# Sliding-window grouped-query attention and gated channel mix, each with normalisation

A Trainium2 kernel in raw Bass, and a series of changes to it. Each change is traced through the code, then its result is given.

The kernel walks 32 blocks of 128 tokens, grouped in superblocks of four, through a projection, windowed attention with a row maximum, a residual and normalisation, and a gated channel mix. The tensor engine projects each piece into PSUM; the scalar, vector and GpSimd engines split keys and queries into three bf16 parts, which are spilled to `k_dram` and `q_dram` and stacked back as 96 rows of `ks` and `qs`, so that one matmul sums six part products. The scalar engine takes exponentials, activations and normalisations, the vector engine maxima, transposes and residuals, and GpSimd masks and differences. Each engine runs its own queue, and every order across engines, PSUM banks included, comes from semaphore waits written by hand.

## The inputs

The reference program's inputs, by name, type and shape:

~~~text
L0_attn_x: float32 [1, 4096, 256]
L0_attn_Wq: float32 [256, 256]
L0_attn_bq: float32 [256]
L0_attn_Wk: float32 [256, 64]
L0_attn_bk: float32 [64]
L0_attn_Wv: float32 [256, 64]
L0_attn_bv: float32 [64]
L0_attn_Wo: float32 [256, 256]
L0_attn_bo: float32 [256]
L0_ffn_W_r: float32 [256, 256]
L0_ffn_W_k: float32 [256, 256]
L0_ffn_W_v: float32 [256, 256]
L0_ffn_mu_r: float32 [256]
L0_ffn_mu_k: float32 [256]
~~~

## The kernel

This version passes the check below. Parts that the changes do not touch are left out, as marked.

~~~python
from contextlib import ExitStack
import concourse.bass as bass
from concourse import mybir
F32 = mybir.dt.float32
BF16 = mybir.dt.bfloat16
ALU = mybir.AluOpType
ACT = mybir.ActivationFunctionType
AX_X = mybir.AxisListType.X
P = 128
HEADS = 16
GROUPS = 4
HPG = HEADS // GROUPS
WINDOW = 128
BLK = 128
SUB = 32
NSUB = BLK // SUB
TILE_KEYS = WINDOW + SUB
SB_BLKS = 4
SB = SB_BLKS * BLK
NTILE = GROUPS * NSUB
TPB = 3
NMAXB = -(-NTILE // TPB)
NSCORE = 2 * GROUPS
PARTS = 3
MPARTS = 2
Q_PART = (0, 1, 2, 0, 1, 0)
K_PART = (2, 1, 0, 1, 0, 0)
Q_RUNS = (3, 2, 1)
NREP = len(Q_PART)
VCOL = 32
MASKED = -1e30
RING = 4
EPS = 1e-5
def attention_channel_mix(nc, x_nat, x_feat, w_first, w_rest, out):
    S, D = out.shape[1], out.shape[2]
    DH = D // HEADS
    DKV = GROUPS * DH
    DC = D // P
    NBLK = S // BLK
    NSB = S // SB
    QCH = D // P
    NCH = QCH + 1
    ROWS = NREP * DH
    SCALE = float(DH) ** -0.5
    assert 2 * DKV == P and ROWS == 96 and NBLK % SB_BLKS == 0 and NSB % 2 == 0
    N_COLS = NCH + 2 * DC
    MU_COL = NCH
    assert QCH * 2 == HPG and GROUPS * SUB == BLK
    out_blk = out.rearrange("b (t p) d -> (b t) p d", p=BLK)
    q_dram = nc.dram_tensor("q_parts", [2, SB_BLKS, QCH, PARTS, P, BLK], BF16, kind="Internal").ap()
    k_dram = nc.dram_tensor("k_parts", [PARTS, DKV, S], BF16, kind="Internal").ap()
    SPILLS = 16
    Q_STACKS = 16 * len(Q_RUNS)
    STACKS = 2 * Q_STACKS
    MAX_IN = 16 * MPARTS
    with ExitStack() as ctx:
        def sb(name, shape, dt=F32):
            return ctx.enter_context(nc.sbuf_tensor(name, shape, dt))
        def bank(name, dt=F32):
            return ctx.enter_context(nc.psum_tensor(name, [P, 512], dt))
        def sem(name):
            return ctx.enter_context(nc.semaphore(name))
        ident = sb("ident", [P, P])
        ident_b = sb("ident_b", [P, P], BF16)
        edge_f = sb("edge_f", [P, 2, SUB])
        edge_mask = sb("edge_mask", [P, 2, SUB], BF16)
        first_f = sb("first_f", [P, NSUB, TILE_KEYS])
        first_mask = sb("first_mask", [P, NSUB, TILE_KEYS], BF16)
        first = sb("first", [P, N_COLS + DC * NCH * P])
        small_cols = first[:, 0:N_COLS]
        wqkv = first[:, N_COLS:].rearrange("p (c n) -> p c n", c=DC)
        rest_w = sb("rest_w", [P, D + DC * D + 3 * DC * D])
        bo_b = rest_w[:, 0:D]
        wo = rest_w[:, D:D + DC * D].rearrange("p (c n) -> p c n", c=DC)
        w_t = rest_w[:, D + DC * D:].rearrange("p (w c n) -> p w c n", w=3, c=DC)
        minus_half = sb("minus_half", [P, 2])
        edge_k = sb("edge_k", [P, GROUPS, 2 * RING * NSUB, SUB], BF16)
        warm = sb("warm", [P, 1])
        idle_rows = sb("idle_rows", [P, 512], BF16)
        x_in = sb("x_in", [P, 2, SB_BLKS, D])
        x_bo = sb("x_bo", [P, 4, D])
        x_t = sb("x_t", [P, 2, DC, SB])
        kv_proj = sb("kv_proj", [P, SB])
        rest = sb("rest", [P, NCH, SB])
        parts_k = sb("parts_k", [P, PARTS, SB], BF16)
# ... lines 86 to 181 left out
        s_relu = sem("s_relu")
        s_act_k = sem("s_act_k")
        s_v = sem("s_v")
        s_gated = sem("s_gated")
        s_out = sem("s_out")
        s_store = [sem("s_store0"), sem("s_store1")]
        def on(u):
            return 0 <= u < NBLK
        def ahead(u, first=2):
            return u % SB_BLKS == 0 and first <= u // SB_BLKS < NSB
        def of_piece(p):
            return (0, 0, BLK) if p == 0 else (0, BLK, SB) if p == 1 else (p - 1, 0, SB)
        def part(p, m, a):
            s, c0, c1 = of_piece(p)
            if m == 0:
                return by_block(parts_k[:, PARTS - 1 - a, c0:c1])
            return parts_q[:, c0 // BLK:c1 // BLK, m - 1, a]
        def by_block(ap):
            return ap.rearrange("p (j t) -> p j t", t=BLK)
        def loaded(s):
            return (s // 2 + 1) * 16
        def feat_here(p):
            return (s_xt_head, 16) if p == 0 else (s_xt[(p - 1) % 2], loaded(p - 1))
        def spilled_k(p):
            return (s_spill_k0, 16) if p == 0 else (s_spill_k, p * 16)
        def spilled_q(p):
            return (s_spill_q0, SPILLS) if p == 0 else (s_spill_q, p * SPILLS)
        def stacked(t):
            j, s = t % SB_BLKS, t // SB_BLKS
            if s == 0:
                return (s_stack_rest if j else s_stack_head, STACKS)
            return (s_stack, s * Q_STACKS) if j else (s_stack0, s * STACKS)
        def scored(t, i):
            if t == 0:
                return i // 2 + 1
            return t * NSCORE - NSCORE // 2 + i + 1
        def half_of(t):
            return range(NSCORE) if t else range(1, NSCORE, 2)
        def max_bank(t, i):
            if t % SB_BLKS in (1, 2, 3) and t:
                return (max_ps[0], max_ps[1], proj_ps)[i % 3]
            return max_ps[i % 2]
        block = ctx.enter_context(nc.Block())
        @block.sync
        def _(sp):
            def load_feat(p):
                s, c0, c1 = of_piece(p)
                if s >= 2:
                    sp.wait_ge(s_proj, (p - 1) * NCH)
                    sp.nop(nofuse=True)
                sp.dma_start(x_t[:, s % 2, :, c0:c1], x_feat[s][:, :, c0:c1]).then_inc(feat_here(p)[0], 16)
            def load_nat(s):
                if s >= 2:
                    sp.wait_ge(s_xbo, (s - 1) * SB_BLKS)
                    sp.nop(nofuse=True)
                sp.dma_start(x_in[:, s % 2], x_nat[s]).then_inc(s_x[s % 2], 16)
            def spill_q(p):
                s, c0, c1 = of_piece(p)
                sp.wait_ge(s_lo, p * NCH + NCH)
                sp.nop(nofuse=True)
                sp.dma_start(q_dram[s % 2, c0 // BLK:c1 // BLK].rearrange("j m a p t -> p (j m a) t"),
                             parts_q[:, c0 // BLK:c1 // BLK].rearrange("p j m a t -> p (j m a) t")
                             ).then_inc(spilled_q(p)[0], 16)
            def spill_k(p):
                s, c0, c1 = of_piece(p)
                sp.wait_ge(s_lo, p * NCH + 1)
                sp.nop(nofuse=True)
                sp.dma_start(k_dram[:, :, bass.ds(s * SB + c0, c1 - c0)].rearrange("a p t -> p a t"),
                             parts_k[0:DKV, :, c0:c1]).then_inc(spilled_k(p)[0], 16)
            def stack_k(p):
                s, c0, c1 = of_piece(p)
                sp.wait_ge(*spilled_k(p))
                if s >= 2:
                    sp.wait_ge(s_score, scored((s - 1) * SB_BLKS - 1, NSCORE - 1))
                sp.nop(nofuse=True)
                cols = slice(0, WINDOW + SB) if s else slice(WINDOW + c0, WINDOW + c1)
                lo = s * SB - WINDOW if s else c0
                done = s_stack0 if s else s_stack_rest if p else s_stack_head
                row = 0
                for run in Q_RUNS:
                    sp.dma_start(ks[row:row + run * DH, s % 2, :, cols],
                                 k_dram[PARTS - run:].rearrange("a (d g) t -> (a d) g t", g=GROUPS)
                                 [:, :, bass.ds(lo, cols.stop - cols.start)]).then_inc(done, 16)
                    row += run * DH
            def stack_q(p, lo, hi):
                s = of_piece(p)[0]
                sp.wait_ge(*spilled_q(p))
                if s >= 2:
                    sp.wait_ge(s_score, scored((s - 1) * SB_BLKS - 1, NSCORE - 1))
                row = 0
                for run in Q_RUNS:
                    sp.dma_start(qs[row:row + run * DH, s % 2, lo:hi].rearrange("r j (m x) g t -> r (j m) (x g t)", m=QCH),
                                 q_dram[s % 2, lo:hi, :, 0:run].rearrange("j m a (d y) t -> (a d) (j m) (y t)", d=DH)
                                 ).then_inc(stacked(s * SB_BLKS + lo)[0], 16)
                    row += run * DH
            def max_in(t):
                sp.wait_ge(s_maxrow, t + 1)
                sp.nop(nofuse=True)
                for a in range(MPARTS):
                    sp.dma_start(qs[ROWS + a:ROWS + a + 1, t // SB_BLKS % 2, t % SB_BLKS].rearrange("a h g t -> a (h g t)"),
                                 max_rows[a::MPARTS, t % 2]).then_inc(s_maxin[t % 2], 16)
            def store(t):
                sp.wait_ge(s_out, t + 1)
                sp.nop(nofuse=True)
                sp.dma_start(out_blk[t], out_t[:, t % 2]).then_inc(s_store[t % 2], 16)
            load_feat(0)
            load_feat(1)
# ... lines 289 to 299 left out
            load_nat(1)
            sp.dma_start(rest_w[:, :], w_rest).then_inc(s_restw, 16)
            max_in(1)
            load_feat(3)
# ... lines 304 to 342 left out
            for buf in range(2):
                sp.wait_ge(s_store[buf], 16 * (NBLK // 2) + 1)
                sp.nop(nofuse=True)
        @block.gpsimd
        def _(pool):
            def x_plus_bo(t):
                if t >= 4:
                    pool.wait_ge(s_y1, t - 4 + 1)
                pool.wait_ge(s_x[t // SB_BLKS % 2], loaded(t // SB_BLKS))
                if t == 0:
                    pool.wait_ge(s_restw, 16)
                nc.gpsimd.tensor_tensor(x_bo[:, t % 4], x_in[:, t // SB_BLKS % 2, t % SB_BLKS], bo_b,
                                        ALU.add).then_inc(s_xbo, 1)
            def low_part(p, m):
                s, c0, c1 = of_piece(p)
                pool.wait_ge(s_mid, p * NCH + m + 1)
                nc.gpsimd.tensor_tensor(part(p, m, 2), by_block(rest[:, m, c0:c1]), part(p, m, 1),
                                        ALU.subtract).then_inc(s_lo, 1)
            def mask(t, i):
                if t == 0 and i % 2 == 0:
                    return
                pool.wait_ge(s_exp, scored(t, i))
                pool.nop(nofuse=True)
                v = probs[:, t % 2, i].rearrange("p (h q) -> p h q", q=BLK)
                sign = 1 if i % 2 else -1
                nc.gpsimd.affine_select(out=v, in_=v, compare_op=ALU.is_ge if i % 2 else ALU.is_gt, fill=0.0,
                                        base=0, pattern=[[0, HPG], [sign, BLK]],
                                        channel_multiplier=-sign).then_inc(s_prob, 1)
            def root(t, i):
                pool.wait_ge(s_ln[i], t * 3 + 3)
                nc.gpsimd.tensor_tensor(rstd[:, i:i + 1], var[:, i:i + 1], minus_half[:, i:i + 1],
                                        ALU.pow).then_inc(s_rstd[i], 1)
                pool.wait_ge(s_rstd[i], t + 1)
                nc.gpsimd.tensor_scalar(shift[:, i:i + 1], mv[:, i, 0:1], rstd[:, i:i + 1], -1.0, ALU.mult,
                                        ALU.mult).then_inc(s_shift[i], 1)
            def difference(t):
                pool.wait_ge(s_x2t, t + 1)
                if t:
                    pool.wait_ge(s_mix, t * 4)
                if t and t % SB_BLKS == 0:
                    pool.wait_ge(s_x2p, t // SB_BLKS)
                k0 = t % SB_BLKS * BLK
                nc.gpsimd.tensor_tensor(diff[:, :, :], x2_t[:, :, k0 + 1:k0 + 1 + BLK], x2_t[:, :, k0:k0 + BLK],
                                        ALU.subtract).then_inc(s_diff, 1)
# ... lines 387 to 536 left out
        @block.scalar
        def _(act):
            def high_part(p, m):
                s, c0, c1 = of_piece(p)
                ps = head_banks[p][m] if p < 2 else proj_ps
                act.wait_ge(s_proj, p * NCH + m + 1)
                if s:
                    if m:
                        act.wait_ge(s_spill_q, (p - 1) * SPILLS)
                    else:
                        act.wait_ge(s_spill_k, (p - 1) * 16)
                    if p == 2:
                        act.wait_ge(*(spilled_q(0) if m else spilled_k(0)))
                nc.scalar.activation(part(p, m, 0), by_block(ps[:, 0:c1 - c0]), ACT.Identity,
                                     bias=small_cols[:, m:m + 1]).then_inc(s_hi, 1)
                if m == 0 and p >= 2:
                    act.wait_ge(s_vtr, p)
                    kv_copy(p, ps)
            def kv_copy(p, ps):
                s, c0, c1 = of_piece(p)
                nc.scalar.activation(kv_proj[:, c0:c1], ps[:, 0:c1 - c0], ACT.Identity,
                                     bias=small_cols[:, 0:1]).then_inc(s_pcp, 1)
            def middle_part(p, m):
                s, c0, c1 = of_piece(p)
                act.wait_ge(s_rest, p * NCH + m + 1)
                nc.scalar.copy(part(p, m, 1), by_block(rest[:, m, c0:c1])).then_inc(s_mid, 1)
                if m == 0 and p < 2:
                    kv_copy(p, head_banks[p][0])
            def edge_keys(t):
                j, s = t % SB_BLKS, t // SB_BLKS
                act.wait_ge(*stacked(t if s == 0 else s * SB_BLKS))
                if t >= RING:
                    act.wait_ge(s_maxsc, (t - RING + 2) * NMAXB)
                slot = edge_k[0:ROWS].rearrange("r g (e n b) k -> r g e n (b k)", e=2, b=NSUB)
                keys = ks[0:ROWS, s % 2, :, WINDOW + j * BLK:WINDOW + (j + 1) * BLK]
                nc.scalar.copy(slot[:, :, :, t % RING], keys.unsqueeze(2).to_broadcast([ROWS, GROUPS, 2, BLK])
                               ).then_inc(s_edge, 1)
            def exps(t, i):
                if t == 0 and i % 2 == 0:
                    return
                act.wait_ge(s_score, scored(t, i))
                if i <= 1 and t >= 2:
                    act.wait_ge(s_av, t - 1)
                nc.scalar.activation(probs[:, t % 2, i], score_ps[i % 2][:, :], ACT.Exp, scale=SCALE).then_inc(s_exp, 1)
            def first_norm(t):
                act.wait_ge(s_shift[0], t + 1)
                if t >= 3:
                    act.wait_ge(s_x2tr, t - 3 + 1)
                    act.wait_ge(s_y2, t - 3 + 1)
                nc.scalar.activation(x2[:, t % 3], y1[:, :], ACT.Identity, bias=shift[:, 0:1],
                                     scale=rstd[:, 0:1]).then_inc(s_x2, 1)
            def x2_t_copy(t):
                act.wait_ge(s_x2tr, t + 1)
                if t >= SB_BLKS:
                    act.wait_ge(s_mix, (t - 2) * 4)
                k0 = 1 + t % SB_BLKS * BLK
                nc.scalar.copy(x2_t[:, :, k0:k0 + BLK],
                               gen1[:, 0:DC * BLK].rearrange("p (c q) -> p c q", q=BLK)).then_inc(s_x2t, 1)
            def tanh(t):
                act.wait_ge(s_r, t + 1)
                if t >= 1:
                    act.wait_ge(s_gated, t - 1 + 1)
                nc.scalar.activation(tanh_r[:, t % 1], gen0[:, 0:D], ACT.Tanh, scale=0.5).then_inc(s_tanh, 1)
            def relu(t):
                act.wait_ge(s_k, t + 1)
                nc.scalar.activation(relu_k[:, :, :], gen0[:, 0:DC * BLK].rearrange("p (c q) -> p c q", q=BLK),
                                     ACT.Relu).then_inc(s_relu, 1)
            def square(t):
                act.wait_ge(s_relu, t + 1)
                if t:
                    act.wait_ge(s_v, t)
                nc.scalar.activation(act_k[:, :, :], relu_k[:, :, :], ACT.Square).then_inc(s_act_k, 1)
            def second_norm(t):
                act.wait_ge(s_shift[1], t + 1)
                if t >= 2:
                    act.wait_ge(s_store[t % 2], 16 * (t // 2) + 1)
                nc.scalar.activation(out_t[:, t % 2], y2[:, :], ACT.Identity, bias=shift[:, 1:2],
                                     scale=rstd[:, 1:2]).then_inc(s_out, 1)
            def load_first():
                act.dma_start(first[:, :], w_first).then_inc(s_first, 16)
            def warm_up():
                act.wait_ge(s_const, 1)
                nc.scalar.activation(warm[:, :], minus_half[:, 0:1], ACT.Exp)
            def stack_first():
                act.wait_ge(*spilled_q(0))
                row = 0
                for run in Q_RUNS:
                    act.dma_start(qs[row:row + run * DH, 0, 0].rearrange("r (m x) g t -> r m (x g t)", m=QCH),
                                  q_dram[0, 0, :, 0:run].rearrange("m a (d y) t -> (a d) m (y t)", d=DH)
                                  ).then_inc(s_stack_head, 16)
                    row += run * DH
            load_first()
# ... lines 629 to 792 left out
            second_norm(28)
            relu(30)
            square(30)
            second_norm(29)
            tanh(31)
            relu(31)
            square(31)
            second_norm(30)
            second_norm(31)
        @block.vector
        def _(dve):
            def rest_part(p, m):
                s, c0, c1 = of_piece(p)
                ps = head_banks[p][m] if p < 2 else proj_ps
                dve.wait_ge(s_hi, p * NCH + m + 1)
                if m == 0 and p >= 2:
                    dve.wait_ge(s_pcp, p + 1)
                if s:
                    dve.wait_ge(s_lo, p * NCH - NCH + m + 1)
                nc.vector.scalar_tensor_tensor(out=by_block(rest[:, m, c0:c1]), in0=by_block(ps[:, 0:c1 - c0]),
                                               scalar=small_cols[:, m:m + 1], in1=part(p, m, 0),
                                               op0=ALU.add, op1=ALU.subtract).then_inc(s_rest, 1)
            def val_copy(p):
                s, c0, c1 = of_piece(p)
                dve.wait_ge(s_vtr, p + 1)
                if s >= 2:
                    dve.wait_ge(s_av, s * SB_BLKS - 3)
                nc.vector.tensor_copy(vals[:, s % 2, c0 // BLK:c1 // BLK, :, 0:DH],
                                      proj_ps[:, c0:c1].rearrange("p (j x g d) -> p j x g d", x=2, g=GROUPS, d=DH)[:, :, 1]
                                      ).then_inc(s_val, 1)
            def tile_q(t):
                s, j = t // SB_BLKS, t % SB_BLKS
                if j < 2:
                    dve.wait_ge(*stacked(t))
                if t >= 2:
                    dve.wait_ge(s_maxsc, (t - 1) * NMAXB)
                nc.vector.tensor_copy(q_tiles[0:ROWS, j % 2].rearrange("r n (h q) -> r n h q", q=SUB),
                                      qs[0:ROWS, s % 2, j].rearrange("r h g (n q) -> r (g n) h q", q=SUB)
                                      ).then_inc(s_tiles, 1)
            def tile_max(t, i):
                n = min(TPB, NTILE - TPB * i)
                dve.wait_ge(s_maxsc, t * NMAXB + i + 1)
                nc.vector.tensor_reduce(neg_max[:, TPB * i:TPB * i + n],
                                        max_bank(t, i)[:, 0:n * TILE_KEYS].rearrange("p (n k) -> p n k", k=TILE_KEYS),
                                        AX_X, ALU.max, negate=True).then_inc(s_max, 1)
            def turn_max(t):
                dve.wait_ge(s_max, t * NMAXB + NMAXB)
                nc.vector.tensor_copy(max_parts[:, :, 0], neg_max[:, :]).then_inc(s_mx, 1)
                dve.wait_ge(s_mx, t * 2 + 1)
                nc.vector.tensor_tensor(max_parts[:, :, 1], neg_max[:, :], max_parts[:, :, 0], ALU.subtract).then_inc(s_mx, 1)
                dve.wait_ge(s_mx, t * 2 + 2)
                if t >= 2:
                    dve.wait_ge(s_maxin[t % 2], t // 2 * MAX_IN)
                nc.vector.transpose(max_rows[:, t % 2], max_parts[:, :, :].rearrange("p n a -> p (n a)")).then_inc(s_maxrow, 1)
            def moments(t, i, y, y_done, stats):
                dve.wait_ge(y_done, t + 1)
                nc.vector.bn_stats(stats[:, :], y[:, :]).then_inc(s_ln[i], 1)
                dve.wait_ge(s_ln[i], t * 3 + 1)
                dve.nop(nofuse=True)
                nc.vector.bn_aggr(mv[:, i], stats[:, :]).then_inc(s_ln[i], 1)
                dve.wait_ge(s_ln[i], t * 3 + 2)
                nc.vector.tensor_scalar(var[:, i:i + 1], mv[:, i, 1:2], EPS, None, ALU.add).then_inc(s_ln[i], 1)
            def token_before(t):
                if t and t % SB_BLKS == 0:
                    dve.wait_ge(s_x2t, t)
                    nc.vector.tensor_copy(x2_t[:, :, 0:1], x2_t[:, :, SB:SB + 1]).then_inc(s_x2p, 1)
            def mixed(t, w):
                dve.wait_ge(s_diff, t + 1)
                if t:
                    dve.wait_ge(s_k if w else s_r, t)
                k0 = t % SB_BLKS * BLK
                for c in range(DC):
# ... lines 865 to 868 left out
            def gate(t):
                dve.wait_ge(s_v, t + 1)
                dve.wait_ge(s_tanh, t + 1)
                nc.vector.scalar_tensor_tensor(out=gated[:, :], in0=tanh_r[:, t % 1], scalar=1.0,
                                               in1=gen0[:, 0:D], op0=ALU.add, op1=ALU.mult).then_inc(s_gated, 1)
            def second_residual(t):
                dve.wait_ge(s_gated, t + 1)
                dve.wait_ge(s_x2, t + 1)
                if t:
                    dve.wait_ge(s_out, t)
                nc.vector.scalar_tensor_tensor(out=y2[:, :], in0=gated[:, :], scalar=0.5,
                                               in1=x2[:, t % 3], op0=ALU.mult, op1=ALU.add).then_inc(s_y2, 1)
            def second_moments(t):
                moments(t, 1, y2, s_y2, stats2)
            def turn_out(t):
                dve.wait_ge(s_av, t + 1)
                nc.vector.transpose(att_q[:, :, :].rearrange("p b v -> p (b v)"), av_ps[:, :]).then_inc(s_att_q, 1)
            def normalise(t):
                dve.wait_ge(s_att_q, t + 1)
                nc.vector.reciprocal(recip[:, :].unsqueeze(2), att_q[:, :, DH:DH + 1]).then_inc(s_recip, 1)
                dve.wait_ge(s_recip, t + 1)
                nc.vector.tensor_tensor(att[:, :, :, :].rearrange("p n h d -> p h n d"),
                                        att_q[:, :, 0:DH].rearrange("p (h n) d -> p h n d", n=NSUB),
                                        recip[:, :].rearrange("p (h n) -> p h n", n=NSUB).unsqueeze(3)
                                        .to_broadcast([P, HPG, NSUB, DH]), ALU.mult).then_inc(s_att, 1)
            def turn_in(t):
                dve.wait_ge(s_att, t + 1)
                if t:
                    dve.wait_ge(s_wo_ps, t)
                nc.vector.transpose(att_c[:, :, :].rearrange("p c (n q) -> p n c q", q=SUB),
                                    att[:, :, :, :].rearrange("p n (c h) d -> p n c (h d)", c=DC)).then_inc(s_att_c, 1)
            def first_residual(t):
                dve.wait_ge(s_wo_ps, t + 1)
                dve.wait_ge(s_xbo, t + 1)
                if t:
                    dve.wait_ge(s_x2, t)
                nc.vector.tensor_tensor(y1[:, :], gen1[:, 0:D], x_bo[:, t % 4], ALU.add).then_inc(s_y1, 1)
            def first_moments(t):
                moments(t, 0, y1, s_y1, stats1)
            def idle_zeros():
                nc.vector.memset(idle_rows[:, :], 0.0).then_inc(s_idle, 1)
            def key_zeros():
                nc.vector.memset(ks[0:ROWS, 0, :, 0:WINDOW], 0.0).then_inc(s_zero, 1)
            def key_ones():
                nc.vector.memset(ks[ROWS:P], 1.0).then_inc(s_ones, 1)
            def other_zeros():
                nc.vector.memset(vals[:, :, :, :, DH:DH + 1], 1.0).then_inc(s_zero, 1)
                nc.vector.memset(vals[:, :, :, :, DH + 1:], 0.0).then_inc(s_zero, 1)
                nc.vector.memset(x2_t[:, :, 0:1], 0.0).then_inc(s_zero, 1)
                for buf in range(2):
                    nc.vector.memset(out_t[:, buf, 0:1], 0.0).then_inc(s_store[buf], 1)
            def identities():
                dve.wait_ge(s_ident, 1)
                nc.vector.tensor_copy(ident_b[:, :], ident[:, :]).then_inc(s_masks, 1)
            def masks():
                dve.wait_ge(s_const, 5 + HPG + 2)
                nc.vector.tensor_copy(edge_mask[ROWS:P], edge_f[ROWS:P]).then_inc(s_rows, 1)
                nc.vector.tensor_copy(first_mask[:, :, :], first_f[:, :, :]).then_inc(s_masks, 1)
            def mask_rows():
                dve.wait_ge(s_masks, 1)
                for buf in range(2):
                    nc.vector.tensor_copy(q_tiles[ROWS:P, buf].rearrange("r n (h q) -> r (n h) q", q=SUB),
                                          ident_b[ROWS:P, ROWS:P].unsqueeze(1).to_broadcast([SUB, NTILE * HPG, SUB])
                                          ).then_inc(s_rows, 1)
                dve.wait_ge(s_rows, 1)
                for role in range(2):
                    nc.vector.tensor_copy(edge_k[ROWS:P, :, role * RING * NSUB:(role + 1) * RING * NSUB],
                                          edge_mask[ROWS:P, role].unsqueeze(1).unsqueeze(1)
                                          .to_broadcast([SUB, GROUPS, RING * NSUB, SUB])).then_inc(s_rows, 1)
            key_ones()
            idle_zeros()
            rest_part(0, 0)
            rest_part(0, 1)
            rest_part(0, 2)
            key_zeros()
            other_zeros()
            masks()
            rest_part(1, 0)
            identities()
            rest_part(1, 1)
            rest_part(1, 2)
            val_copy(0)
            tile_q(0)
            tile_max(0, 0)
            val_copy(1)
            mask_rows()
# ... lines 955 to 1138 left out
            token_before(31)
        @block.tensor
        def _(pe):
            def project_chunk(p, m):
                s, c0, c1 = of_piece(p)
                ps = head_banks[p][m] if p < 2 else proj_ps
                if m == 0:
                    if p == 0:
                        pe.wait_ge(s_first, 16)
                    pe.wait_ge(*feat_here(p))
                if m == 0 and p == 2:
                    pe.wait_ge(s_val, p)
                elif m == 0 and p >= 3:
                    pe.wait_ge(s_max, (s * SB_BLKS - 4) * NMAXB)
                elif m == 1 and p >= 2:
                    pe.wait_ge(s_rest, p * NCH + 1)
                elif m == 2 and p >= 2:
                    pe.wait_ge(s_max, (s * SB_BLKS - 2) * NMAXB)
                for c in range(DC):
                    ins = nc.tensor.matmul(ps[:, 0:c1 - c0], wqkv[:, c, m * P:(m + 1) * P], x_t[:, s % 2, c, c0:c1],
                                           start=(c == 0), stop=(c == DC - 1))
                ins.then_inc(s_proj, 1)
            def v_turn(p):
                s, c0, c1 = of_piece(p)
                if p == 0:
                    pe.wait_ge(s_ident, 1)
                pe.wait_ge(s_pcp, p + 1)
                if p == 0:
                    pe.wait_ge(s_rest, p * NCH + 1)
                elif p == 1:
                    pe.wait_ge(s_val, p)
                elif p >= 2:
                    pe.wait_ge(s_max, (s * SB_BLKS - 1) * NMAXB)
                for b in range(c0 // BLK, c1 // BLK):
                    ins = nc.tensor.transpose(proj_ps[:, b * BLK:(b + 1) * BLK],
                                              kv_proj[:, b * BLK:(b + 1) * BLK], ident[:, :])
                ins.then_inc(s_vtr, 1)
            def max_scores(t, i):
                j, s = t % SB_BLKS, t // SB_BLKS
                if i == 0:
                    if t == 0:
                        pe.wait_ge(s_zero, 4)
                        pe.wait_ge(s_masks, 2)
                    pe.wait_ge(s_tiles, t + 1)
                earlier = [k for k in range(i) if max_bank(t, k) is max_bank(t, i)]
                if earlier:
                    pe.wait_ge(s_max, t * NMAXB + earlier[-1] + 1)
                elif max_bank(t, i) is not proj_ps:
                    if t:
                        pe.wait_ge(s_max, (t - 1) * NMAXB + max(k for k in range(NMAXB) if max_bank(t - 1, k) is max_bank(t, i)) + 1)
                elif j == 1 and s < NSB - 1:
                    pe.wait_ge(s_rest, s * NCH + 8)
                elif j == 1 and s == NSB - 1:
                    pe.wait_ge(s_max, t * NMAXB - 6)
                elif j == 2 and s < NSB - 1:
                    pe.wait_ge(s_rest, s * NCH + 9)
                elif j == 2 and s == NSB - 1:
                    pe.wait_ge(s_max, t * NMAXB)
                elif j == 3 and s < NSB - 1:
                    pe.wait_ge(s_val, s + 3)
                elif j == 3 and s == NSB - 1:
                    pe.wait_ge(s_max, t * NMAXB)
                tiles = range(TPB * i, min(TPB * (i + 1), NTILE))
                out_ps = max_bank(t, i)[:, 0:len(tiles) * TILE_KEYS]
                if i == 0 and t:
                    pe.wait_ge(s_edge, t + 1)
                    if t == 1:
                        pe.wait_ge(s_rows, 5)
                for k, tile in enumerate(tiles):
                    g, n = tile // NSUB, tile % NSUB
                    dst = out_ps[:, k * TILE_KEYS:(k + 1) * TILE_KEYS]
                    k0 = j * BLK + n * SUB
                    if t:
                        nc.tensor.matmul(dst[:, SUB:WINDOW], q_tiles[0:ROWS, j % 2, tile],
                                         ks[0:ROWS, s % 2, g, k0 + SUB:k0 + WINDOW], start=(k == 0), stop=False,
                                         skip_group_check=True)
                        a, b = (t - 1) % RING * NSUB + n, (RING + t % RING) * NSUB + n
                        ins = nc.tensor.matmul(dst.rearrange("p (e k) -> p e k", k=SUB)[:, 0::NSUB],
                                               q_tiles[:, j % 2, tile], edge_k[:, g, a:b + 1:b - a], start=False,
                                               stop=(k == len(tiles) - 1), skip_group_check=True)
                    else:
                        nc.tensor.matmul(dst, ident_b[:, :], first_mask[:, n], start=(k == 0), stop=False,
                                         skip_group_check=True)
                        ins = nc.tensor.matmul(dst, q_tiles[0:ROWS, j % 2, tile], ks[0:ROWS, s % 2, g, k0:k0 + TILE_KEYS],
                                               start=False, stop=(k == len(tiles) - 1), skip_group_check=True)
                ins.then_inc(s_maxsc, 1)
            def score(t, i):
                if t == 0 and i % 2 == 0:
                    return
                j, s, g = t % SB_BLKS, t // SB_BLKS, i // 2
                if i == 1 and t == 0:
                    pe.wait_ge(s_ones, 1)
                if i == 0 or (i == 1 and t == 0):
                    pe.wait_ge(s_maxin[t % 2], (t // 2 + 1) * MAX_IN)
                if t:
                    pe.wait_ge(s_exp, scored(t, i) - 2)
                elif i > 1:
                    pe.wait_ge(s_exp, scored(t, i) - 1)
                k0 = j * BLK + (WINDOW if i % 2 else 0)
                nc.tensor.matmul(score_ps[i % 2][:, :].rearrange("p (h q) -> p h q", q=BLK),
                                 ks[0:ROWS + MPARTS, s % 2, g, k0:k0 + BLK], qs[0:ROWS + MPARTS, s % 2, j, :, g, :],
                                 start=True, stop=True).then_inc(s_score, 1)
            def values(t, half):
                if half == 0:
                    if t in (0, 1) or t % SB_BLKS == 0:
                        pe.wait_ge(s_val, 1 + t if t < 2 else t // SB_BLKS + 2)
                    if t == 0:
                        pe.wait_ge(s_rest, 6)
                    pe.wait_ge(s_prob, scored(t, NSCORE - 1))
                    if t:
# ... lines 1249 to 1257 left out
            def second_product(t):
                pe.wait_ge(s_act_k, t + 1)
                for c in range(DC):
                    ins = nc.tensor.matmul(gen0[:, 0:D], act_k[:, c], w_t[:, 2, c], start=(c == 0),
                                           stop=(c == DC - 1))
                ins.then_inc(s_v, 1)
            def turn_x2(t):
                pe.wait_ge(s_x2, t + 1)
                for c in range(DC):
                    ins = nc.tensor.transpose(gen1[:, c * BLK:(c + 1) * BLK], x2[:, t % 3, c * P:(c + 1) * P],
                                              ident[:, :])
                ins.then_inc(s_x2tr, 1)
            def r_product(t):
                pe.wait_ge(s_mix, t * 4 + 2)
                if t == 0:
                    pe.wait_ge(s_rest, 4)
                if t:
                    pe.wait_ge(s_gated, t)
                for c in range(DC):
                    ins = nc.tensor.matmul(gen0[:, 0:D], mix[:, 0, c], w_t[:, 0, c], start=(c == 0),
                                           stop=(c == DC - 1))
                ins.then_inc(s_r, 1)
            def k_product(t):
                pe.wait_ge(s_mix, t * 4 + 4)
                pe.wait_ge(s_tanh, t + 1)
                for o in range(DC):
                    for c in range(DC):
                        ins = nc.tensor.matmul(gen0[:, o * BLK:(o + 1) * BLK], w_t[:, 1, c, o * P:(o + 1) * P],
                                               mix[:, 1, c], start=(c == 0), stop=(c == DC - 1))
                ins.then_inc(s_k, 1)
            def output_product(t):
                pe.wait_ge(s_att_c, t + 1)
                if t == 0:
                    pe.wait_ge(s_restw, 16)
                if t == 0:
                    pe.wait_ge(s_rest, 5)
                if t:
                    pe.wait_ge(s_x2t, t)
                for c in range(DC):
                    ins = nc.tensor.matmul(gen1[:, 0:D], att_c[:, c], wo[:, c], start=(c == 0),
                                           stop=(c == DC - 1))
                ins.then_inc(s_wo_ps, 1)
            def keep_running(n, ps):
                pe.wait_ge(s_idle, 1)
                if ps is av_ps:
                    pe.wait_ge(s_rest, 2 * NCH)
                for _ in range(n):
                    nc.tensor.matmul(ps[:, :], idle_rows[:, 0:P], idle_rows[:, :], start=True, stop=True)
            score(0, 0)
            project_chunk(0, 0)
            project_chunk(0, 1)
            project_chunk(0, 2)
            project_chunk(1, 0)
            project_chunk(1, 1)
            v_turn(0)
            project_chunk(1, 2)
            keep_running(6, score_ps[0])
            v_turn(1)
            keep_running(22, score_ps[0])
            max_scores(0, 0)
            max_scores(0, 1)
            keep_running(3, score_ps[0])
            project_chunk(2, 0)
            max_scores(0, 2)
            max_scores(0, 3)
            keep_running(6, score_ps[0])
            max_scores(0, 4)
            max_scores(0, 5)
            project_chunk(2, 1)
            keep_running(8, score_ps[0])
            max_scores(1, 0)
            max_scores(1, 1)
            max_scores(1, 2)
            score(0, 1)
            keep_running(6, av_ps)
            max_scores(1, 3)
            score(0, 2)
            max_scores(1, 4)
            max_scores(1, 5)
            score(0, 3)
            score(0, 4)
            max_scores(2, 0)
            project_chunk(2, 2)
            max_scores(2, 1)
            score(0, 5)
            score(0, 6)
            max_scores(2, 2)
            max_scores(2, 3)
            score(0, 7)
            score(1, 0)
# ... lines 1348 to 1524 left out
def _columns(a, n):
    return a.reshape(n, P).T
def kernel(**inputs):
    import numpy as np
    import concourse.bacc as bacc
    from concourse.bass_utils import run_bass_kernel_spmd
    def given(name):
        return np.asarray(inputs[name])
    x = given("L0_attn_x")
    B, S, D = x.shape
    DH = D // HEADS
    NSB, DC = B * S // SB, D // P
    x_nat = x.reshape(NSB, SB_BLKS, P, D).transpose(0, 2, 1, 3)
    x_feat = x.reshape(NSB, SB, DC, P).transpose(0, 3, 2, 1)
    def by_lane(a):
        return a.reshape(a.shape[:-1] + (GROUPS, 2, 2, DH)).swapaxes(-4, -3).swapaxes(-3, -1).reshape(a.shape)
    def by_dim(a):
        return a.reshape(a.shape[:-1] + (GROUPS, DH)).swapaxes(-2, -1).reshape(a.shape)
    wqkv = np.concatenate([by_dim(given("L0_attn_Wk")), given("L0_attn_Wv"), by_lane(given("L0_attn_Wq"))], axis=1)
    cols = [by_dim(given("L0_attn_bk")), given("L0_attn_bv"), by_lane(given("L0_attn_bq")), given("L0_ffn_mu_r"),
            given("L0_ffn_mu_k")]
    cols = np.concatenate(cols)
    w_first = np.concatenate([_columns(cols, cols.size // P)]
                             + [wqkv[c * P:(c + 1) * P] for c in range(DC)], axis=1)
    wo = given("L0_attn_Wo").reshape(GROUPS, 2, 2, DH, D).swapaxes(0, 1).reshape(D, D)
    halves = [wo] + [given(n).T for n in ("L0_ffn_W_r", "L0_ffn_W_k", "L0_ffn_W_v")]
    w_rest = np.concatenate([np.broadcast_to(given("L0_attn_bo"), (P, D))]
                            + [w[c * P:(c + 1) * P] for w in halves for c in range(DC)], axis=1)
    nc = bacc.Bacc("TRN2", target_bir_lowering=False, num_devices=1)
    arrays, args = {}, []
    for name, a in (("x_nat", x_nat), ("x_feat", x_feat), ("w_first", w_first), ("w_rest", w_rest)):
        arrays[name] = np.ascontiguousarray(a)
        args.append(nc.dram_tensor(name, a.shape, mybir.dt.from_np(a.dtype), kind="ExternalInput").ap())
    args.append(nc.dram_tensor("out_0", x.shape, F32, kind="ExternalOutput").ap())
    attention_channel_mix(nc, *args)
    r = run_bass_kernel_spmd(nc, [arrays], core_ids=[0])
    return r.results[0]["out_0"]
~~~

## The check

Each version is built for the chip and then run in the instruction-level simulator with its race detector on. The run must end, and the outputs must be finite and agree with the reference within bounds. A version can fail by a data race (a PSUM bank conflict among them), a semaphore race, a deadlock, NaN or inf, wrong values, a read of memory that it has not written, or a refusal by the build. The simulator fills memory that was never written with NaN and refuses most reads of bytes that still belong to an earlier tile.

## Change 1, to the kernel above

~~~diff
--- before.py
+++ after.py
@@ -549,19 +549,15 @@
                         act.wait_ge(*(spilled_q(0) if m else spilled_k(0)))
                 nc.scalar.activation(part(p, m, 0), by_block(ps[:, 0:c1 - c0]), ACT.Identity,
                                      bias=small_cols[:, m:m + 1]).then_inc(s_hi, 1)
-                if m == 0 and p >= 2:
-                    act.wait_ge(s_vtr, p)
-                    kv_copy(p, ps)
-            def kv_copy(p, ps):
-                s, c0, c1 = of_piece(p)
-                nc.scalar.activation(kv_proj[:, c0:c1], ps[:, 0:c1 - c0], ACT.Identity,
-                                     bias=small_cols[:, 0:1]).then_inc(s_pcp, 1)
+                if m == 0:
+                    if s:
+                        act.wait_ge(s_vtr, p)
+                    nc.scalar.activation(kv_proj[:, c0:c1], ps[:, 0:c1 - c0], ACT.Identity,
+                                         bias=small_cols[:, 0:1]).then_inc(s_pcp, 1)
             def middle_part(p, m):
                 s, c0, c1 = of_piece(p)
                 act.wait_ge(s_rest, p * NCH + m + 1)
                 nc.scalar.copy(part(p, m, 1), by_block(rest[:, m, c0:c1])).then_inc(s_mid, 1)
-                if m == 0 and p < 2:
-                    kv_copy(p, head_banks[p][0])
             def edge_keys(t):
                 j, s = t % SB_BLKS, t // SB_BLKS
                 act.wait_ge(*stacked(t if s == 0 else s * SB_BLKS))
@@ -805,8 +801,6 @@
                 s, c0, c1 = of_piece(p)
                 ps = head_banks[p][m] if p < 2 else proj_ps
                 dve.wait_ge(s_hi, p * NCH + m + 1)
-                if m == 0 and p >= 2:
-                    dve.wait_ge(s_pcp, p + 1)
                 if s:
                     dve.wait_ge(s_lo, p * NCH - NCH + m + 1)
                 nc.vector.scalar_tensor_tensor(out=by_block(rest[:, m, c0:c1]), in0=by_block(ps[:, 0:c1 - c0]),
@@ -936,7 +930,6 @@
                                           edge_mask[ROWS:P, role].unsqueeze(1).unsqueeze(1)
                                           .to_broadcast([SUB, GROUPS, RING * NSUB, SUB])).then_inc(s_rows, 1)
             key_ones()
-            idle_zeros()
             rest_part(0, 0)
             rest_part(0, 1)
             rest_part(0, 2)
@@ -1151,6 +1144,7 @@
                 elif m == 0 and p >= 3:
                     pe.wait_ge(s_max, (s * SB_BLKS - 4) * NMAXB)
                 elif m == 1 and p >= 2:
+                    pe.wait_ge(s_pcp, p + 1)
                     pe.wait_ge(s_rest, p * NCH + 1)
                 elif m == 2 and p >= 2:
                     pe.wait_ge(s_max, (s * SB_BLKS - 2) * NMAXB)
@@ -1297,12 +1291,10 @@
                     ins = nc.tensor.matmul(gen1[:, 0:D], att_c[:, c], wo[:, c], start=(c == 0),
                                            stop=(c == DC - 1))
                 ins.then_inc(s_wo_ps, 1)
-            def keep_running(n, ps):
+            def keep_running(n):
                 pe.wait_ge(s_idle, 1)
-                if ps is av_ps:
-                    pe.wait_ge(s_rest, 2 * NCH)
                 for _ in range(n):
-                    nc.tensor.matmul(ps[:, :], idle_rows[:, 0:P], idle_rows[:, :], start=True, stop=True)
+                    nc.tensor.matmul(score_ps[0][:, :], idle_rows[:, 0:P], idle_rows[:, :], start=True, stop=True)
             score(0, 0)
             project_chunk(0, 0)
             project_chunk(0, 1)
@@ -1311,25 +1303,19 @@
             project_chunk(1, 1)
             v_turn(0)
             project_chunk(1, 2)
-            keep_running(6, score_ps[0])
             v_turn(1)
-            keep_running(22, score_ps[0])
             max_scores(0, 0)
             max_scores(0, 1)
-            keep_running(3, score_ps[0])
             project_chunk(2, 0)
             max_scores(0, 2)
             max_scores(0, 3)
-            keep_running(6, score_ps[0])
             max_scores(0, 4)
             max_scores(0, 5)
             project_chunk(2, 1)
-            keep_running(8, score_ps[0])
             max_scores(1, 0)
             max_scores(1, 1)
             max_scores(1, 2)
             score(0, 1)
-            keep_running(6, av_ps)
             max_scores(1, 3)
             score(0, 2)
             max_scores(1, 4)
~~~

The change issues the `kv_proj` copy right after `high_part` for every piece, moves the `s_pcp` wait from `rest_part` to `project_chunk`, and drops the idle matmuls with `idle_zeros`. Two things are to be checked: whether the `kv_proj` copy and `rest_part` never read one PSUM bank at the same time, and whether `project_chunk(p, 1)` overwrites `proj_ps` only after both have read it.

`high_part(p, 0)` reads `ps` on the scalar engine and adds 1 to `s_hi`. The copy into `kv_proj` now follows it on that queue, reads the same `ps` and adds 1 to `s_pcp`. For piece 0 `if s:` is false, so nothing stands between the two. On the vector engine `rest_part(0, 0)` waits for `dve.wait_ge(s_hi, p * NCH + m + 1)`, which is 1, and then reads `head_banks[0][0]`, the same `ps`. That 1 is sent by the first activation, so the second can still be reading the bank. The Trainium skill's page "PSUM — Partial Sum Buffer" counts two engines reading one bank and quadrant at once as a collision.

`project_chunk(p, 1)` for p >= 2 waits for `s_pcp` >= p + 1 and `s_rest` >= p * NCH + 1, one increment from each reader, so its overwrite comes after both. Those waits order the tensor engine against the readers and not the readers against each other: already in piece 0 the scalar and vector reads are unordered.

Verdict: it fails with a data race.

Result: the version failed with a data race.

~~~text
PsumBankConflict: PSUM bank conflict (core 0): DVE READ(proj_ps) and the earlier Activation READ(proj_ps) both use PSUM bank 7, partitions 0-31, and nothing orders them: the earlier instruction is Activation instruction #3 and engine DVE is only synchronized with Activation instructions through #2. Two engines may not access one 2048-byte PSUM bank within the same 32-partition quadrant at the same time, reads included and whether or not their bytes overlap (here partitions 0-127 on Activation and 0-127 on DVE): the bank is one single-ported RAM per partition and the hardware does not arbitrate. On trn2 the NEFF runs to completion and NRT reports TRAINIUM_NC_ERROR_TYPE_PSUM_COLLISION (NRT_EXEC_COMPLETED_WITH_ERR, code 1004), a colliding read can return corrupted data and a colliding Activation or DVE write is mostly dropped; measured for every pairing of a PE write, an Activation read or write and a DVE read or write in one block, clean across quadrants and across banks. Order the two with a semaphore wait, or put them on different banks. (neuron-cc's scheduler fences such pairs, in a pass concourse does not run; Tile serializes the accesses to each PSUM bank.)
[cut]
~~~

## Change 2, to the kernel above

~~~diff
--- before.py
+++ after.py
@@ -254,15 +254,15 @@
                 if s >= 2:
                     sp.wait_ge(s_score, scored((s - 1) * SB_BLKS - 1, NSCORE - 1))
                 sp.nop(nofuse=True)
-                cols = slice(0, WINDOW + SB) if s else slice(WINDOW + c0, WINDOW + c1)
-                lo = s * SB - WINDOW if s else c0
-                done = s_stack0 if s else s_stack_rest if p else s_stack_head
-                row = 0
-                for run in Q_RUNS:
-                    sp.dma_start(ks[row:row + run * DH, s % 2, :, cols],
-                                 k_dram[PARTS - run:].rearrange("a (d g) t -> (a d) g t", g=GROUPS)
-                                 [:, :, bass.ds(lo, cols.stop - cols.start)]).then_inc(done, 16)
-                    row += run * DH
+                for rep in range(NREP):
+                    src = k_dram[K_PART[rep]].rearrange("(g d) t -> d g t", d=DH)
+                    rows = slice(rep * DH, (rep + 1) * DH)
+                    if s == 0:
+                        sp.dma_start(ks[rows, 0, :, WINDOW + c0:WINDOW + c1],
+                                     src[:, :, c0:c1]).then_inc(s_stack_rest if p else s_stack_head, 16)
+                    else:
+                        sp.dma_start(ks[rows, s % 2],
+                                     src[:, :, bass.ds(s * SB - WINDOW, WINDOW + SB)]).then_inc(s_stack0, 16)
             def stack_q(p, lo, hi):
                 s = of_piece(p)[0]
                 sp.wait_ge(*spilled_q(p))
~~~

The change makes `stack_k` fill `ks` with one DMA per repetition, six in all, each reading `k_dram[K_PART[rep]]` as `(g d)`, instead of one per run. Two things are to be checked: whether the thresholds built on `STACKS` equal the increments that the stacking DMAs now send, and whether the part index and `(g d)` order match what `part` and `by_dim` put into `k_dram`.

`stack_k(0)` now issues `NREP` = 6 DMAs of 16 each and sends 96 to `s_stack_head`. `stack_first` sends 3 * 16 = 48 to the same semaphore for the queries of block 0, so 144 arrive. `STACKS` is still `2 * Q_STACKS` = 96, and `stacked(0)` returns `(s_stack_head, STACKS)`. `tile_q(0)` waits for that 96 and reads `qs[0:ROWS, ...]`. Keys are issued from SP and queries from ACT, and the Trainium skill's page "DMA: Bandwidth & Descriptors" says that completion is not FIFO even per issuing engine. Six key DMAs reach 96 with no query row landed; three of each reach it too. The wait does not name one set of writers.

`part(p, 0, a)` stores part a in slot 2 - a, so `k_dram[K_PART[rep]]` yields parts 0, 1, 2, 1, 2, 2 instead of 2, 1, 0, 1, 0, 0. `by_dim` puts channels at d * 4 + g, while `(g d)` expects g * 16 + d. The values are wrong as well, but the ambiguous wait runs before any output is compared.

Verdict: it fails with a semaphore race.

Result: the version failed with a semaphore race.

~~~text
SemaphoreRace: DVE (I-3229) waits for semaphore $127 s_stack_head >= 96, which can be met by SP (I-67) (incremented it to 16), SP (I-68) (incremented it to 32), SP (I-69) (incremented it to 48), Activation (I-1854) (incremented it to 64), SP (I-70) (incremented it to 80), Activation (I-1855) (incremented it to 96) and also by Activation (I-1854) (incremented it to 64), SP (I-70) (incremented it to 80), Activation (I-1855) (incremented it to 96), SP (I-71) (incremented it to 112), Activation (I-1856) (incremented it to 128), SP (I-72) (incremented it to 144): on hardware the wait may pass after either.
~~~

## Change 3, to the kernel above

~~~diff
--- before.py
+++ after.py
@@ -254,15 +254,15 @@
                 if s >= 2:
                     sp.wait_ge(s_score, scored((s - 1) * SB_BLKS - 1, NSCORE - 1))
                 sp.nop(nofuse=True)
-                cols = slice(0, WINDOW + SB) if s else slice(WINDOW + c0, WINDOW + c1)
-                lo = s * SB - WINDOW if s else c0
-                done = s_stack0 if s else s_stack_rest if p else s_stack_head
-                row = 0
-                for run in Q_RUNS:
-                    sp.dma_start(ks[row:row + run * DH, s % 2, :, cols],
-                                 k_dram[PARTS - run:].rearrange("a (d g) t -> (a d) g t", g=GROUPS)
-                                 [:, :, bass.ds(lo, cols.stop - cols.start)]).then_inc(done, 16)
-                    row += run * DH
+                for rep in range(NREP):
+                    src = k_dram[K_PART[rep]].rearrange("(g d) t -> d g t", d=DH)
+                    rows = slice(rep * DH, (rep + 1) * DH)
+                    if s == 0:
+                        sp.dma_start(ks[rows, 0, :, WINDOW + c0:WINDOW + c1],
+                                     src[:, :, c0:c1]).then_inc(s_stack_rest if p else s_stack_head, 16)
+                    else:
+                        sp.dma_start(ks[rows, s % 2],
+                                     src[:, :, bass.ds(s * SB - WINDOW, WINDOW + SB)]).then_inc(s_stack0, 16)
             def stack_q(p, lo, hi):
                 s = of_piece(p)[0]
                 sp.wait_ge(*spilled_q(p))
@@ -936,7 +936,6 @@
                                           edge_mask[ROWS:P, role].unsqueeze(1).unsqueeze(1)
                                           .to_broadcast([SUB, GROUPS, RING * NSUB, SUB])).then_inc(s_rows, 1)
             key_ones()
-            idle_zeros()
             rest_part(0, 0)
             rest_part(0, 1)
             rest_part(0, 2)
@@ -1297,12 +1296,10 @@
                     ins = nc.tensor.matmul(gen1[:, 0:D], att_c[:, c], wo[:, c], start=(c == 0),
                                            stop=(c == DC - 1))
                 ins.then_inc(s_wo_ps, 1)
-            def keep_running(n, ps):
+            def keep_running(n):
                 pe.wait_ge(s_idle, 1)
-                if ps is av_ps:
-                    pe.wait_ge(s_rest, 2 * NCH)
                 for _ in range(n):
-                    nc.tensor.matmul(ps[:, :], idle_rows[:, 0:P], idle_rows[:, :], start=True, stop=True)
+                    nc.tensor.matmul(score_ps[0][:, :], idle_rows[:, 0:P], idle_rows[:, :], start=True, stop=True)
             score(0, 0)
             project_chunk(0, 0)
             project_chunk(0, 1)
@@ -1311,25 +1308,19 @@
             project_chunk(1, 1)
             v_turn(0)
             project_chunk(1, 2)
-            keep_running(6, score_ps[0])
             v_turn(1)
-            keep_running(22, score_ps[0])
             max_scores(0, 0)
             max_scores(0, 1)
-            keep_running(3, score_ps[0])
             project_chunk(2, 0)
             max_scores(0, 2)
             max_scores(0, 3)
-            keep_running(6, score_ps[0])
             max_scores(0, 4)
             max_scores(0, 5)
             project_chunk(2, 1)
-            keep_running(8, score_ps[0])
             max_scores(1, 0)
             max_scores(1, 1)
             max_scores(1, 2)
             score(0, 1)
-            keep_running(6, av_ps)
             max_scores(1, 3)
             score(0, 2)
             max_scores(1, 4)
~~~

The change makes `stack_k` issue one DMA per repetition, indexed by `K_PART` and read as `(g d)`, and removes the idle matmuls and `idle_zeros`. Two things are to be checked: whether each `ks` row receives the key part and dimension that the matching `qs` row needs, and whether a wait for `STACKS` passes only after every key and query stacking DMA has landed.

`qs` takes its rows from `0:run` for runs 3, 2, 1, so its query parts are 0, 1, 2, 0, 1, 0, and the matching key parts are 2, 1, 0, 1, 0, 0. `part` stores key part a at `PARTS - 1 - a`, so the slots read by `k_dram[K_PART[rep]]`, 2, 1, 0, 1, 0, 0, hold parts 0, 1, 2, 1, 2, 2. `by_dim` also leaves dimension d of group g in channel 4d + g, while `"(g d) t -> d g t"` takes channel 16g + d. Rows and dimensions are both mispaired, which would show only in the output.

`STACKS` stays 2 * 48 = 96. Into `s_stack_head` go six key DMAs from SP, 96, and three query DMAs from `stack_first` on ACT, 48, making 144. No line orders the landing of one group against the other. `tile_q(0)` waits for 96: six keys without any query meet it, and so do three keys with three queries. It may therefore pass with `qs` unfilled, and this wait is met long before an output is compared.

Verdict: it fails with a semaphore race.

Result: the version failed with a semaphore race.

~~~text
SemaphoreRace: DVE (I-3228) waits for semaphore $127 s_stack_head >= 96, which can be met by SP (I-67) (incremented it to 16), SP (I-68) (incremented it to 32), SP (I-69) (incremented it to 48), Activation (I-1854) (incremented it to 64), SP (I-70) (incremented it to 80), Activation (I-1855) (incremented it to 96) and also by Activation (I-1854) (incremented it to 64), SP (I-70) (incremented it to 80), Activation (I-1855) (incremented it to 96), SP (I-71) (incremented it to 112), Activation (I-1856) (incremented it to 128), SP (I-72) (incremented it to 144): on hardware the wait may pass after either.
~~~

## Change 4, to the kernel above

~~~diff
--- before.py
+++ after.py
@@ -24,7 +24,7 @@
 PARTS = 3
 MPARTS = 2
 Q_PART = (0, 1, 2, 0, 1, 0)
-K_PART = (2, 1, 0, 1, 0, 0)
+K_PART = (0, 0, 0, 1, 1, 2)
 Q_RUNS = (3, 2, 1)
 NREP = len(Q_PART)
 VCOL = 32
@@ -936,7 +936,6 @@
                                           edge_mask[ROWS:P, role].unsqueeze(1).unsqueeze(1)
                                           .to_broadcast([SUB, GROUPS, RING * NSUB, SUB])).then_inc(s_rows, 1)
             key_ones()
-            idle_zeros()
             rest_part(0, 0)
             rest_part(0, 1)
             rest_part(0, 2)
@@ -1297,12 +1296,10 @@
                     ins = nc.tensor.matmul(gen1[:, 0:D], att_c[:, c], wo[:, c], start=(c == 0),
                                            stop=(c == DC - 1))
                 ins.then_inc(s_wo_ps, 1)
-            def keep_running(n, ps):
+            def keep_running(n):
                 pe.wait_ge(s_idle, 1)
-                if ps is av_ps:
-                    pe.wait_ge(s_rest, 2 * NCH)
                 for _ in range(n):
-                    nc.tensor.matmul(ps[:, :], idle_rows[:, 0:P], idle_rows[:, :], start=True, stop=True)
+                    nc.tensor.matmul(score_ps[0][:, :], idle_rows[:, 0:P], idle_rows[:, :], start=True, stop=True)
             score(0, 0)
             project_chunk(0, 0)
             project_chunk(0, 1)
@@ -1311,25 +1308,19 @@
             project_chunk(1, 1)
             v_turn(0)
             project_chunk(1, 2)
-            keep_running(6, score_ps[0])
             v_turn(1)
-            keep_running(22, score_ps[0])
             max_scores(0, 0)
             max_scores(0, 1)
-            keep_running(3, score_ps[0])
             project_chunk(2, 0)
             max_scores(0, 2)
             max_scores(0, 3)
-            keep_running(6, score_ps[0])
             max_scores(0, 4)
             max_scores(0, 5)
             project_chunk(2, 1)
-            keep_running(8, score_ps[0])
             max_scores(1, 0)
             max_scores(1, 1)
             max_scores(1, 2)
             score(0, 1)
-            keep_running(6, av_ps)
             max_scores(1, 3)
             score(0, 2)
             max_scores(1, 4)
~~~

The change reorders the constant `K_PART`, removes every printed `keep_running` call along with the `idle_zeros()` call, and fixes `keep_running` to `score_ps[0]`. Two things are to be checked: whether the key parts that `stack_k` places in `ks` still pair correctly with `Q_PART`, and whether the remaining waits order every PSUM bank's use without the removed `s_idle` and `s_rest` waits.

`stack_k` never indexes `K_PART`; it loops over `Q_RUNS` = (3, 2, 1) and reads `k_dram[PARTS - run:]`. `part(p, 0, a)` stores key part a in slot 2 - a, so the runs place key parts 2, 1, 0, then 1, 0, then 0. `stack_q` reads `0:run`, which gives query parts 0, 1, 2, then 0, 1, then 0. The six pairs are those whose part numbers sum to at most 2, and the reordered constant does not touch them.

The idle matmuls wrote `score_ps[0]` and `av_ps`, and `s_idle` guarded their input `idle_rows`; `key_ones`, ahead of `idle_zeros` on the vector queue, keeps its own `s_ones` wait in `score`. `score` returns for even i at t = 0, so `score(1, 0)` now writes `score_ps[0]` first. `score(1, 2)` waits for `s_exp` >= 7 - 2 = 5: four exponentials of block 0 and `exps(1, 0)`, the reader of that bank. The removed `pe.wait_ge(s_rest, 2 * NCH)` asked for 6, but `project_chunk(2, 1)`, earlier on the tensor queue, already waits for 2 * 3 + 1 = 7. No bank loses its order.

Verdict: it passes the check.

Result: the version passed the check.

## Change 5, to the kernel above

~~~diff
--- before.py
+++ after.py
@@ -24,7 +24,7 @@
 PARTS = 3
 MPARTS = 2
 Q_PART = (0, 1, 2, 0, 1, 0)
-K_PART = (2, 1, 0, 1, 0, 0)
+K_PART = (0, 0, 0, 1, 1, 2)
 Q_RUNS = (3, 2, 1)
 NREP = len(Q_PART)
 VCOL = 32
@@ -51,7 +51,7 @@
     k_dram = nc.dram_tensor("k_parts", [PARTS, DKV, S], BF16, kind="Internal").ap()
     SPILLS = 16
     Q_STACKS = 16 * len(Q_RUNS)
-    STACKS = 2 * Q_STACKS
+    STACKS = 16 * NREP + Q_STACKS
     MAX_IN = 16 * MPARTS
     with ExitStack() as ctx:
         def sb(name, shape, dt=F32):
@@ -194,7 +194,7 @@
         def part(p, m, a):
             s, c0, c1 = of_piece(p)
             if m == 0:
-                return by_block(parts_k[:, PARTS - 1 - a, c0:c1])
+                return by_block(parts_k[:, a, c0:c1])
             return parts_q[:, c0 // BLK:c1 // BLK, m - 1, a]
         def by_block(ap):
             return ap.rearrange("p (j t) -> p j t", t=BLK)
@@ -254,15 +254,15 @@
                 if s >= 2:
                     sp.wait_ge(s_score, scored((s - 1) * SB_BLKS - 1, NSCORE - 1))
                 sp.nop(nofuse=True)
-                cols = slice(0, WINDOW + SB) if s else slice(WINDOW + c0, WINDOW + c1)
-                lo = s * SB - WINDOW if s else c0
-                done = s_stack0 if s else s_stack_rest if p else s_stack_head
-                row = 0
-                for run in Q_RUNS:
-                    sp.dma_start(ks[row:row + run * DH, s % 2, :, cols],
-                                 k_dram[PARTS - run:].rearrange("a (d g) t -> (a d) g t", g=GROUPS)
-                                 [:, :, bass.ds(lo, cols.stop - cols.start)]).then_inc(done, 16)
-                    row += run * DH
+                for rep in range(NREP):
+                    src = k_dram[K_PART[rep]].rearrange("(g d) t -> d g t", d=DH)
+                    rows = slice(rep * DH, (rep + 1) * DH)
+                    if s == 0:
+                        sp.dma_start(ks[rows, 0, :, WINDOW + c0:WINDOW + c1],
+                                     src[:, :, c0:c1]).then_inc(s_stack_rest if p else s_stack_head, 16)
+                    else:
+                        sp.dma_start(ks[rows, s % 2],
+                                     src[:, :, bass.ds(s * SB - WINDOW, WINDOW + SB)]).then_inc(s_stack0, 16)
             def stack_q(p, lo, hi):
                 s = of_piece(p)[0]
                 sp.wait_ge(*spilled_q(p))
@@ -549,19 +549,15 @@
                         act.wait_ge(*(spilled_q(0) if m else spilled_k(0)))
                 nc.scalar.activation(part(p, m, 0), by_block(ps[:, 0:c1 - c0]), ACT.Identity,
                                      bias=small_cols[:, m:m + 1]).then_inc(s_hi, 1)
-                if m == 0 and p >= 2:
-                    act.wait_ge(s_vtr, p)
-                    kv_copy(p, ps)
-            def kv_copy(p, ps):
-                s, c0, c1 = of_piece(p)
-                nc.scalar.activation(kv_proj[:, c0:c1], ps[:, 0:c1 - c0], ACT.Identity,
-                                     bias=small_cols[:, 0:1]).then_inc(s_pcp, 1)
+                if m == 0:
+                    if s:
+                        act.wait_ge(s_vtr, p)
+                    nc.scalar.activation(kv_proj[:, c0:c1], ps[:, 0:c1 - c0], ACT.Identity,
+                                         bias=small_cols[:, 0:1]).then_inc(s_pcp, 1)
             def middle_part(p, m):
                 s, c0, c1 = of_piece(p)
                 act.wait_ge(s_rest, p * NCH + m + 1)
                 nc.scalar.copy(part(p, m, 1), by_block(rest[:, m, c0:c1])).then_inc(s_mid, 1)
-                if m == 0 and p < 2:
-                    kv_copy(p, head_banks[p][0])
             def edge_keys(t):
                 j, s = t % SB_BLKS, t // SB_BLKS
                 act.wait_ge(*stacked(t if s == 0 else s * SB_BLKS))
@@ -805,7 +801,7 @@
                 s, c0, c1 = of_piece(p)
                 ps = head_banks[p][m] if p < 2 else proj_ps
                 dve.wait_ge(s_hi, p * NCH + m + 1)
-                if m == 0 and p >= 2:
+                if m == 0:
                     dve.wait_ge(s_pcp, p + 1)
                 if s:
                     dve.wait_ge(s_lo, p * NCH - NCH + m + 1)
@@ -1538,10 +1534,8 @@
     x_feat = x.reshape(NSB, SB, DC, P).transpose(0, 3, 2, 1)
     def by_lane(a):
         return a.reshape(a.shape[:-1] + (GROUPS, 2, 2, DH)).swapaxes(-4, -3).swapaxes(-3, -1).reshape(a.shape)
-    def by_dim(a):
-        return a.reshape(a.shape[:-1] + (GROUPS, DH)).swapaxes(-2, -1).reshape(a.shape)
-    wqkv = np.concatenate([by_dim(given("L0_attn_Wk")), given("L0_attn_Wv"), by_lane(given("L0_attn_Wq"))], axis=1)
-    cols = [by_dim(given("L0_attn_bk")), given("L0_attn_bv"), by_lane(given("L0_attn_bq")), given("L0_ffn_mu_r"),
+    wqkv = np.concatenate([given("L0_attn_Wk"), given("L0_attn_Wv"), by_lane(given("L0_attn_Wq"))], axis=1)
+    cols = [given("L0_attn_bk"), given("L0_attn_bv"), by_lane(given("L0_attn_bq")), given("L0_ffn_mu_r"),
             given("L0_ffn_mu_k")]
     cols = np.concatenate(cols)
     w_first = np.concatenate([_columns(cols, cols.size // P)]
~~~

The change stores key parts and key weights in plain order, stacks keys with six DMAs chosen by `K_PART`, raises `STACKS`, and copies to `kv_proj` before `rest_part`. Two things are to be checked: whether `K_PART`, `part` and the `(g d)` view give each `ks` row the key that its `qs` row needs, and whether `STACKS` equals the increments sent to `s_stack_head`, `s_stack_rest` and `s_stack0`.

`part(p, 0, a)` now writes `parts_k[:, a, c0:c1]`, and `stack_k` reads `k_dram[K_PART[rep]]`, so the six row groups of `ks` hold key parts 0, 0, 0, 1, 1, 2. The `qs` rows come from `0:run` and hold query parts 0, 1, 2, 0, 1, 0. The pairs are exactly those with a sum of at most 2. Without `by_dim`, `Wk` and `bk` keep channel 16g + d, and `"(g d) t -> d g t"` puts it at row d, group g.

`STACKS` is 16 * 6 + 48 = 144. Six key DMAs send 96 and three query DMAs 48: to `s_stack_head` for block 0, to `s_stack_rest` for the other blocks of superblock 0, and to `s_stack0` in each later one, where the threshold is s * 144. Every increment is needed.

`rest_part(p, 0)` waits for `s_pcp` >= p + 1, so the `kv_proj` copy has left the bank before the vector read. The copy itself needs no `s_rest`, and for p >= 2 `project_chunk(p, 1)`, which reuses the bank, waits for `s_rest`, after both.

Verdict: it passes the check.

Result: the version passed the check.

## Change 6, on top of change 4

~~~diff
--- before.py
+++ after.py
@@ -24,7 +24,7 @@
 PARTS = 3
 MPARTS = 2
 Q_PART = (0, 1, 2, 0, 1, 0)
-K_PART = (0, 0, 0, 1, 1, 2)
+K_PART = (2, 1, 0, 1, 0, 0)
 Q_RUNS = (3, 2, 1)
 NREP = len(Q_PART)
 VCOL = 32
@@ -1529,10 +1529,8 @@
     x_feat = x.reshape(NSB, SB, DC, P).transpose(0, 3, 2, 1)
     def by_lane(a):
         return a.reshape(a.shape[:-1] + (GROUPS, 2, 2, DH)).swapaxes(-4, -3).swapaxes(-3, -1).reshape(a.shape)
-    def by_dim(a):
-        return a.reshape(a.shape[:-1] + (GROUPS, DH)).swapaxes(-2, -1).reshape(a.shape)
-    wqkv = np.concatenate([by_dim(given("L0_attn_Wk")), given("L0_attn_Wv"), by_lane(given("L0_attn_Wq"))], axis=1)
-    cols = [by_dim(given("L0_attn_bk")), given("L0_attn_bv"), by_lane(given("L0_attn_bq")), given("L0_ffn_mu_r"),
+    wqkv = np.concatenate([given("L0_attn_Wk"), given("L0_attn_Wv"), by_lane(given("L0_attn_Wq"))], axis=1)
+    cols = [given("L0_attn_bk"), given("L0_attn_bv"), by_lane(given("L0_attn_bq")), given("L0_ffn_mu_r"),
             given("L0_ffn_mu_k")]
     cols = np.concatenate(cols)
     w_first = np.concatenate([_columns(cols, cols.size // P)]
~~~

The change puts `K_PART` into a different order and passes `L0_attn_Wk` and `L0_attn_bk` to the kernel without the `by_dim` permutation. Two things are to be checked: whether the order of key channels in `k_dram` agrees with the `(d g)` view through which `stack_k` fills `ks`, and whether the `K_PART` order agrees with the parts that `stack_k` places beside `Q_PART`.

Chunk 0 of `wqkv` starts with the 64 columns of `L0_attn_Wk`, now unpermuted, so `k_dram` channel 16g + d holds dimension d of group g. `stack_k` still reads `"a (d g) t -> (a d) g t"` with `g=GROUPS`, which takes channel 4d + g for row d, group g. `by_lane` orders a query chunk as (d, x, g), and `stack_q` puts dimension d into row d beside group g. `score` contracts `ks` and `qs` over these rows. At d = 1, g = 0 the key row is channel 4, dimension 4 of group 0; at d = 4, g = 0 it is channel 16, dimension 0 of group 1. The two numberings agree only where 4d + g = 16g + d, that is d = 5g, at 4 of the 64 positions. `bk` moves with `Wk`, so nothing undoes the shuffle.

`K_PART` is not indexed by `stack_k`, which places parts through `Q_RUNS` and `k_dram[PARTS - run:]`, so its new order alters no pairing. At the other 60 positions the scores multiply a query dimension by the wrong key channel, and the attention output is wrong.

Verdict: it gives wrong values.

Result: the version gave wrong values.

~~~text
output 0 (1, 4096, 256): relative error 1.250e+00 (under 2e-2 is asked for); farthest at (0, 1828, 52): 2.4449188709259033 for -4.030245304107666
~~~

## Change 7, on top of change 5

~~~diff
--- before.py
+++ after.py
@@ -24,7 +24,7 @@
 PARTS = 3
 MPARTS = 2
 Q_PART = (0, 1, 2, 0, 1, 0)
-K_PART = (0, 0, 0, 1, 1, 2)
+K_PART = (2, 1, 0, 1, 0, 0)
 Q_RUNS = (3, 2, 1)
 NREP = len(Q_PART)
 VCOL = 32
@@ -1147,6 +1147,7 @@
                 elif m == 0 and p >= 3:
                     pe.wait_ge(s_max, (s * SB_BLKS - 4) * NMAXB)
                 elif m == 1 and p >= 2:
+                    pe.wait_ge(s_pcp, p + 1)
                     pe.wait_ge(s_rest, p * NCH + 1)
                 elif m == 2 and p >= 2:
                     pe.wait_ge(s_max, (s * SB_BLKS - 2) * NMAXB)
@@ -1293,12 +1294,10 @@
                     ins = nc.tensor.matmul(gen1[:, 0:D], att_c[:, c], wo[:, c], start=(c == 0),
                                            stop=(c == DC - 1))
                 ins.then_inc(s_wo_ps, 1)
-            def keep_running(n, ps):
+            def keep_running(n):
                 pe.wait_ge(s_idle, 1)
-                if ps is av_ps:
-                    pe.wait_ge(s_rest, 2 * NCH)
                 for _ in range(n):
-                    nc.tensor.matmul(ps[:, :], idle_rows[:, 0:P], idle_rows[:, :], start=True, stop=True)
+                    nc.tensor.matmul(score_ps[0][:, :], idle_rows[:, 0:P], idle_rows[:, :], start=True, stop=True)
             score(0, 0)
             project_chunk(0, 0)
             project_chunk(0, 1)
@@ -1307,25 +1306,19 @@
             project_chunk(1, 1)
             v_turn(0)
             project_chunk(1, 2)
-            keep_running(6, score_ps[0])
             v_turn(1)
-            keep_running(22, score_ps[0])
             max_scores(0, 0)
             max_scores(0, 1)
-            keep_running(3, score_ps[0])
             project_chunk(2, 0)
             max_scores(0, 2)
             max_scores(0, 3)
-            keep_running(6, score_ps[0])
             max_scores(0, 4)
             max_scores(0, 5)
             project_chunk(2, 1)
-            keep_running(8, score_ps[0])
             max_scores(1, 0)
             max_scores(1, 1)
             max_scores(1, 2)
             score(0, 1)
-            keep_running(6, av_ps)
             max_scores(1, 3)
             score(0, 2)
             max_scores(1, 4)
~~~

The change reorders `K_PART`, adds an `s_pcp` wait before `project_chunk(p, 1)` for later pieces, and removes the printed `keep_running` calls. Two things are to be checked: whether `Q_PART` and the reordered `K_PART` still pair the same query and key parts across the rows of `qs` and `ks`, and whether `s_pcp` can reach `p + 1` without work that is queued behind the new wait.

`stack_k` in the version it starts from fills row group rep from `k_dram[K_PART[rep]]`, and `part` stores part a in slot a. The new order gives key parts 2, 1, 0, 1, 0, 0 beside `Q_PART` = 0, 1, 2, 0, 1, 0. The pairs are (0,2), (1,1), (2,0), (0,1), (1,0), (0,0): every pair with a sum of at most 2, once each. `score` sums over all rows, so their order does not matter.

`s_pcp` reaches p + 1 in `high_part(p, 0)`, after `s_proj` from `project_chunk(p, 0)` and `act.wait_ge(s_vtr, p)`. For p = 2 that needs `v_turn(0)`, `v_turn(1)` and `project_chunk(2, 0)`, all ahead of `project_chunk(2, 1)` on the tensor queue. For every p, `rest_part(p, 0)` waits for `s_pcp` >= p + 1 before it raises `s_rest` to p * NCH + 1, which the next line already required; the new wait adds no dependence. The dropped `s_rest` >= 6 wait is covered by the 7 of `project_chunk(2, 1)`.

Verdict: it passes the check.

Result: the version passed the check.
